# A change to a kernel

A Trainium2 kernel in raw Bass. Each change is traced through the code before it is run; then its result is given, and at the end why.

## The inputs

From the reference program:

~~~python
kernel_name = 'mk_adaln_d1_jaxref_r8_e18a4b'
~~~

The reference program's inputs, by name, type and shape:

~~~text
L0_attn_x: float32 [2, 1024, 256]
L0_attn_Wq: float32 [256, 256]
L0_attn_Wk: float32 [256, 256]
L0_attn_Wv: float32 [256, 256]
L0_attn_Wg1: float32 [256, 16]
L0_attn_Wg2: float32 [16, 256]
L0_attn_bg2: float32 [256]
L0_attn_Wgate: float32 [256, 256]
L0_attn_norm_w: float32 [16]
L0_attn_Wo: float32 [256, 256]
L0_ffn_gate_w: float32 [8, 256]
L0_ffn_expert_fc1: float32 [8, 176, 256]
L0_ffn_expert_fc2: float32 [8, 176, 256]
L0_ffn_expert_proj: float32 [8, 256, 176]
L0_ffn_shared_fc1: float32 [704, 256]
L0_ffn_shared_fc2: float32 [704, 256]
L0_ffn_shared_proj: float32 [256, 704]
L0_ffn_shared_gate_w: float32 [1, 256]
L0_c: float32 [2, 256]
L0_wmod: float32 [256, 1536]
~~~

## The kernel

This version passes the check below. Parts that the changes do not touch are left out, as marked.

~~~python
from contextlib import ExitStack
import concourse.bass as bass
from concourse import mybir
F32 = mybir.dt.float32
U32 = mybir.dt.uint32
U16 = mybir.dt.uint16
I32 = mybir.dt.int32
ALU = mybir.AluOpType
ACT = mybir.ActivationFunctionType
AX_X = mybir.AxisListType.X
P = 128
BATCH, SEQ, HID = 2, 1024, 256
# ... lines 13 to 23 left out
BPB = SEQ // BLK
# ... lines 25 to 29 left out
ESLOTS = 40
EGRP = 8
# ... lines 32 to 58 left out
    ring = [2]
# ... lines 60 to 140 left out
def free_dims(ap, dims):
    return bass.AP(ap.tensor, ap.offset, [list(ap.ap[0])] + [list(d) for d in dims])
def adaln_moe(nc, x, cT, wmod, wq, wk, wv, wg1, wg2, bg2, wgate, norm_w, wo,
              router, e_up, e_down, s_up, s_down, out):
    with ExitStack() as ctx:
# ... lines 146 to 153 left out
        ys_dram = nc.dram_tensor("ys_tokens", (TOPK * TOK, HID), F32, kind="Internal").ap()
# ... lines 155 to 276 left out
        row_u = sb("row_u", [P, ESLOTS], U32)
# ... lines 278 to 331 left out
        goal_ready, texp1_ready, odd_ready = sem("goal_ready"), sem("texp1_ready"), sem("odd_ready")
# ... lines 333 to 370 left out
        block = ctx.enter_context(nc.Block())
        @block.sync
        def _(sp):
            sp.dma_start(x_sb[:, 0:TPB, :], x[0:BLK, :].rearrange("(t p) c -> p t c", p=P)).then_inc(ld_x[0], 16)
            sp.dma_start(csb[:, :, :], cT).then_inc(ld_c, 16)
            sp.dma_start(wmod_sb[:, :, 0:2 * HID], wmod.rearrange("(k p) n -> p k n", p=P)[:, :, 0:2 * HID]
                         ).then_inc(ld_mod, 16)
            sp.wait_ge(zero_ready, 4)
            sp.dma_start(wg1_sb[:, :, 0:LOWR], wg1.rearrange("(k p) n -> p k n", p=P)).then_inc(ld_wg, 16)
            for j in range(NPAIR):
                sp.dma_start(wg2_sb[32 * j:32 * j + LOWR, :], wg2).then_inc(ld_wg, 16)
            for j in range(0, NPAIR, 2):
                sp.dma_start(wg2_sb[32 * j + LOWR:32 * j + LOWR + 1, :], bg2.rearrange("(a n) -> a n", a=1)
                             ).then_inc(ld_wg, 16)
            for w_sb, w, s in ((wgate_sb, wgate, ld_wgate), (wv_sb, wv, ld_wv), (wk_sb, wk, ld_wk),
                               (wq_sb, wq, ld_wq)):
                sp.dma_start(w_sb[:, :, :], w.rearrange("(k p) n -> p k n", p=P)).then_inc(s, 16)
            sp.dma_start(wmod_sb[:, :, 2 * HID:6 * HID], wmod.rearrange("(k p) n -> p k n", p=P)[:, :, 2 * HID:6 * HID]
                         ).then_inc(ld_modr, 16)
            for i in range(1, NBLK):
                sp.dma_start(x_sb[:, i * TPB:(i + 1) * TPB, :],
                             x[i * BLK:(i + 1) * BLK, :].rearrange("(t p) c -> p t c", p=P)).then_inc(ld_x[i], 16)
            sp.dma_start(wo_sb[:, :, :], wo.rearrange("(k p) n -> p k n", p=P)).then_inc(ld_wo, 16)
            for h in range(P // HEAD):
                sp.dma_start(nw_sb[h * HEAD:(h + 1) * HEAD, :],
                             norm_w.rearrange("(p a) -> p a", a=1)).then_inc(ld_wo, 16)
            sp.dma_start(rout_sb[:, :, 0:NROUT], router.rearrange("(k p) n -> p k n", p=P)).then_inc(ld_rout, 16)
            for k in range(KC):
                up_rows = s_up[k * P:(k + 1) * P, :].rearrange("p (a f) -> p a f", a=2)
                sp.dma_start(sup_sb[:, k, :, :], up_rows[:, :, 0:(FTS - 1) * P]).then_inc(ld_sh, 16)
                sp.dma_start(sup_tail[:, k, :].rearrange("p (a f) -> p a f", a=2),
                             up_rows[:, :, (FTS - 1) * P:FS]).then_inc(ld_sh, 16)
            sp.dma_start(sdn_sb[:, 0:FTS - 1, :],
                         s_down[0:(FTS - 1) * P, :].rearrange("(f p) n -> p f n", p=P)).then_inc(ld_sh, 16)
            for r in range(0, P, FTAIL):
                sp.dma_start(sdn_sb[r:r + FTAIL, FTS - 1, :], s_down[(FTS - 1) * P:FS, :]).then_inc(ld_sh, 16)
            sp.wait_ge(modf_ready, 1)
            for b in range(BATCH):
                for w, made in enumerate((mod_gain, mod_raw, mod_raw, mod_gain)):
                    p0 = 32 * w + 16 * b
                    sp.dma_start(mod_dram[b:b + 1, w * HID:(w + 1) * HID], made[p0:p0 + 1, :]).then_inc(mod_stored, 16)
            sp.wait_ge(mod_stored, 16 * 4 * BATCH)
            for b in range(BATCH):
                sp.dma_start(rows[:, b, :, :].rearrange("p w n -> p (w n)"),
                             mod_dram[b:b + 1, :].broadcast_to([P, 4 * HID])).then_inc(ld_rows, 16)
            sp.wait_ge(set_used, 2 * NBLK)
            for e in range(NE):
                sp.dma_start(eup[:, e, :, :], e_up[e].rearrange("(k p) n -> p k n", p=P)).then_inc(ld_ex, 16)
            sp.dma_start(edn[:, 0, :, :], e_down[:, 0:FE0, :].rearrange("e p n -> p e n")).then_inc(ld_ex, 16)
            sp.dma_start(edn[0:FE1, 1, :, :], e_down[:, FE0:FE, :].rearrange("e p n -> p e n")).then_inc(ld_ex, 16)
            sp.dma_start(edn_odd, e_down[:, FE1:FE, :].rearrange("e p n -> p e n")).then_inc(ld_ex, 16)
            sp.wait_ge(zero_ready, 7)
            for i in range(0, SPARE, TPB):
                r0 = NE * ESTRIDE + i * P
                sp.dma_start(xs_dram[r0:r0 + TPB * P, :].rearrange("(t p) c -> p t c", p=P),
                             zero_row.unsqueeze(1).broadcast_to([P, TPB, HX])).then_inc(xs_zero, 16)
            sp.wait_ge(end_ready, 1)
            rreg = [sp.alloc_register(f"row{u}") for u in range(EGRP)]
            sp.load(rreg, end_u[0:1, 0:NE])
            for r in rreg:
                end = sp.snap(r, min_val=0, max_val=XS_ROWS - P)
                sp.dma_start(xs_dram[bass.ds(end, P), :], zero_row).then_inc(xs_zero, 16)
            sp.wait_ge(row_ready, 1)
            sp.wait_ge(xs_zero, 16 * (SPARE // TPB + NE))
            sp.wait_ge(xs_ready, 16 * TOPK * NTILE)
            def load_planes(u):
                row = sp.snap(rreg[u], min_val=0, max_val=XS_ROWS - P)
                sp.dma_start_transpose(xp[:, u, :, :], xs_dram[bass.ds(row, P), 0:HID].bitcast(U16)).then_inc(ld_xp[u], 16)
            def load_words(u):
                row = sp.snap(rreg[u], min_val=0, max_val=XS_ROWS - P)
                sp.dma_start(xt_words[:, u // 2, u % 2, HID:HX], xs_dram[bass.ds(row, P), HID:HX]).then_inc(ld_xt[u // 2], 16)
            sp.load(rreg, row_u[0:1, 0:EGRP])
            for u in range(0, EGRP, EGRP // 2):
                for t in range(u, u + EGRP // 2):
                    load_planes(t)
            with sp.Fori(0, ESLOTS // EGRP - 1) as grp:
                sp.load(rreg, row_u[0:1, bass.ds(grp * EGRP + EGRP, EGRP)])
                for u in range(0, EGRP, 2):
                    sp.wait_ge(xT_ready, grp * EGRP + u + 2)
                    load_planes(u)
# ... lines 451 to 457 stand in the diff
                for k in range(TOPK):
                    r0 = k * TOK + q * BLK
                    sp.dma_start(yin[:, q, k, :, :], ys_dram[r0:r0 + BLK, :].rearrange("(t p) c -> p t c", p=P)
                                 ).then_inc(ld_y[q], 16)
            for t in range(NTILE):
                sp.wait_ge(comb_done, t + 1)
                sp.dma_start(out[t * P:(t + 1) * P, :], x_sb[:, t, :]).then_inc(out_stored[t % TPB], 16)
            for s in out_stored:
                sp.wait_ge(s, 16 * (NTILE // TPB))
        @block.gpsimd
        def _(pool):
            g = nc.gpsimd
            steps = Steps(pool, pool_step)
            g.memset(ones[:, :], 1.0).then_inc(ones_ready, 1)
            g.memset(wg1_sb[:, :, :], 0.0).then_inc(zero_ready, 1)
            g.memset(wg2_sb[:, :], 0.0).then_inc(zero_ready, 1)
            g.memset(rout_sb[:, :, :], 0.0).then_inc(zero_ready, 1)
            steps.did(g.memset(lr_bias[:, :], 0.0))
            g.memset(eps_c[:, :], EPS).then_inc(zero_ready, 1)
            steps.did(g.memset(ident[:, :], 0.0))
            steps.sync()
            g.affine_select(out=ident[:, :], in_=ident[:, :], compare_op=ALU.not_equal, fill=1.0,
                            base=0, pattern=[[-1, P]], channel_multiplier=1).then_inc(ident_ready, 1)
            for m in (tri, bd16, causal):
                steps.did(g.memset(m[:, :] if m is not causal else m[:, :, :], 1.0 if m is not bd16 else 1.0 / HEAD))
            steps.did(g.memset(rowreset[:, :, :], 1.0))
            steps.did(g.memset(esil[:, :, FE:ODD0], 0.0))
            steps.did(g.memset(resets[:, :], 1.0))
            steps.sync()
            steps.did(g.affine_select(out=tri[:, :], in_=tri[:, :], compare_op=ALU.is_gt, fill=0.0,
                                      base=0, pattern=[[1, P]], channel_multiplier=-1))
            bd_v = bd16[:, :].rearrange("p (h v) -> p h v", v=HEAD)
            steps.did(g.affine_select(out=bd_v, in_=bd_v, compare_op=ALU.is_ge, fill=0.0,
                                      base=0, pattern=[[-HEAD, P // HEAD], [0, HEAD]], channel_multiplier=1))
            steps.sync()
            steps.did(g.affine_select(out=bd_v, in_=bd_v, compare_op=ALU.is_ge, fill=0.0,
                                      base=HEAD - 1, pattern=[[HEAD, P // HEAD], [0, HEAD]], channel_multiplier=-1))
            for e in range(2):
                half = causal[CHUNK * e:CHUNK * (e + 1), :, :]
                steps.sync()
                steps.did(g.affine_select(out=half, in_=half, compare_op=ALU.is_ge, fill=0.0,
                                          base=0, pattern=[[0, 2 * NPAIR], [1, CHUNK]], channel_multiplier=-1))
            for j in range(0, NPAIR, 2):
                steps.sync()
                steps.did(g.affine_select(out=lr_bias[:, :], in_=lr_bias[:, :], compare_op=ALU.not_equal, fill=1.0,
                                          base=-(32 * j + LOWR), pattern=[[0, 1]], channel_multiplier=1))
            steps.sync()
            steps.did(g.memset(rowreset[:, :, 0:1], 0.0))
            steps.did(g.memset(resets[:, :].rearrange("p (c l) -> p c l", l=CHUNK)[:, :, 0:1], 0.0))
            steps.did(g.iota(iota_i[:, :], [[1, ESLOTS]], base=0, channel_multiplier=0))
            steps.did(g.iota(tok_i[:, :], [[P, NTILE]], base=-NOWHERE, channel_multiplier=1))
            steps.sync()
            steps.did(g.tensor_copy(h2tok[:, :, X_TOK], tok_i[:, :]))
            steps.did(g.memset(h2tok[:, :, X_TURN], float(TOK)))
            steps.did(g.memset(h2tok[:, :, X_NONE], 0.0))
            for b in range(BATCH):
                steps.did(g.memset(h2tok[:, b * (NTILE // BATCH):(b + 1) * (NTILE // BATCH), X_BATCH], float(b)))
            steps.sync()
            for j in range(NPAIR):
                q = slice(32 * j, 32 * j + 32)
                steps.did(g.tensor_scalar(pmask[q, :], bd16[q, 32 * j:32 * j + 32], float(HEAD), None, ALU.mult))
                steps.sync()
            g.tensor_scalar(qsel[:, :], pmask[:, :].rearrange("p (h v) -> p h v", v=HEAD)[:, :, 0], SCALE, None,
                            ALU.mult).then_inc(const_pool, 1)
            steps.did(g.memset(vpad_odd, 0.0))
            steps.sync()
            g.memset(vpad, 0.0).then_inc(zero_ready, 1)
            g.memset(atm, 0.0).then_inc(zero_ready, 1)
            steps.did(g.memset(decay[:, :, :, :], 0.0))
            steps.sync()
            def split_rows(b):
                pool.wait_ge(h2tok_ready, b + 1)
                words = xn2[:, :, :].bitcast(U16).rearrange("p t (c a) -> p t a c", a=2)
                g.tensor_copy(h2row[:, b * TPB:(b + 1) * TPB, 0:HID].bitcast(U16).rearrange("p t (a c) -> p t a c", a=2),
                              words).then_inc(planes_ready, 1)
            for s in range(NBLK + 1):
                def whole_queries(gr):
                    pool.wait_ge(qeo_ready, 4 * s + 2 * gr + 2)
                    g.tensor_tensor(qf[:, gr, :].rearrange("p (c l) -> p c l", c=CPB), qeo[:, gr, :, 0, :],
                                    qeo[:, gr, :, 1, :], ALU.add).then_inc(qf_ready, 1)
                if s >= 2:
                    split_rows(s - 2)
                if s < NBLK:
# ... lines 541 to 555 left out
                    first = 1 if s % BPB == 0 else 0
# ... lines 557 to 559 left out
                    if not first:
# ... lines 561 to 567 left out
            for hf in range(2):
# ... lines 569 to 573 left out
                for n in range(TOPK * NTH):
# ... lines 575 to 578 left out
                    g.indirect_dma_start(out=xs_dram, out_offset=bass.IndirectOffsetOnAxis(ap=pos_u[:, k, t:t + 1], axis=0),
                                         in_=h2row[:, t, :], in_offset=None).then_inc(xs_ready, 16)
            pool.wait_ge(texp1_ready, 1)
            def goals(q):
# ... lines 583 to 596 left out
                g.tensor_tensor(goal[:, at, :, :], turned[:, at, :, :], xt[:, at, :, X_TOK:X_BATCH + 1],
                                ALU.add).then_inc(goal_ready, 4)
                pool.wait_ge(goal_ready, 2 * q + 4)
# ... lines 600 to 602 left out
            def put_rows(q):
                for u in range(min(2, ETILES - 2 * q)):
                    i = 2 * q + u
                    pool.wait_ge(y_out, i + 1)
                    g.indirect_dma_start(out=ys_dram, out_offset=bass.IndirectOffsetOnAxis(ap=goal_u[:, i:i + 1], axis=0),
# ... lines 608 to 632 left out
        def _(act):
# ... lines 634 to 774 left out
                    fill(s, "second")
                    out_squares(b)
                    evac_router(h)
                if fills:
                    exp_ln_tables()
                if s + 1 < NBLK:
                    rstd_of(0, s + 2, 0)
                if h >= 0 and s < NBLK:
                    evac_h2T(h, (1,))
                if b >= 0:
                    out_rms(b)
                if h >= 0 and s < NBLK:
                    evac_router(h)
                if s + 1 < NBLK:
                    x_rows(s + 1)
                if s == NBLK:
                    sgate_exp(h)
                    weight_exps(0)
                if FILL.get((s, "norm")):
                    silu_tables()
                    fill(s, "norm")
                if s < NBLK:
                    if s == 0:
                        evac_mod_rows()
                    evac_v(s, 1)
                    if h >= 0:
                        act.wait_ge(planes_ready, h + 1)
                    for gr in range(KC):
                        wait_unit(act, ("KT", s, gr))
                        a.activation(ktok[:, :, gr, :], bank(("KT", s, gr))[:, :].rearrange("p (t c) -> p t c", t=TPB),
                                     ACT.Copy).then_inc(ktok_ready, 1)
                    if h >= 0:
                        sgate_exp(h)
                if s + 1 < NBLK:
                    evac_xT(s + 1)
                    evac_low_rank(s + 1)
                    z_abs(s + 1)
            fill(NBLK, "stats")
            exp_ln_tables()
            rstd_of(1, NBLK, NBLK - 1)
            silu_tables()
            fill(NBLK, "ln")
            evac_h2T(NBLK - 1)
            fill(NBLK, "transposed")
            evac_router(NBLK - 1)
            exp_ln_tables()
            sgate_exp(NBLK - 1)
            weight_exps(1)
            silu_tables()
            fill(NBLK, "top2")
            fill(NBLK, "scatter")
            def evac_rows(i, u):
                act.wait_ge(ld_xp[u], 16 * (i // EGRP + 1) if isinstance(i, int) else (i - u) * (16 // EGRP) + 16)
                a.activation(xT[:, u % XBUFS, :].bitcast(U16).rearrange("p (k n a) -> p a k n", k=KC, a=2),
                             xp[:, u, :, :].rearrange("p (a k) n -> p a k n", a=2), ACT.Copy).then_inc(xT_ready, 1)
            def evac_hT(q, w):
                act.wait_ge(hTp_full, q + 1)
                a.activation(hTe[:, w % 2, :], o_ps[w % 2][:, 0:3 * P], ACT.Copy).then_inc(hTe_ready, 1)
            def expert_silu(i, u):
                act.wait_ge(up_full, i + 1)
                a.activation(hidden(u), at_ps[2 + u % 2][:, 0:FE], ACT.Silu).then_inc(esilu_done, 1)
            act.wait_ge(texp_ready, 1)
            act.wait_ge(ld_ex, 16 * (NE + 3))
            ereg = [act.alloc_register(f"odd_expert{u}") for u in range(EGRP)]
            wreg = [act.alloc_register(f"word_row{u}") for u in range(EGRP)]
            def load_words(r, u):
                row = act.snap(wreg[r], min_val=0, max_val=XS_ROWS - P)
                act.dma_start(xt_words[:, u // 2, u % 2, HID:HX], xs_dram[bass.ds(row, P), HID:HX]).then_inc(ld_xt[u // 2], 16)
            act.wait_ge(row_ready, 1)
            act.wait_ge(xs_zero, 16 * (SPARE // TPB + NE))
            act.wait_ge(xs_ready, 16 * TOPK * NTILE)
            act.load(wreg, row_u[0:1, 0:EGRP])
            for u in range(EGRP // 2):
                load_words(u, u)
            def odd_rows(d, w, e):
                act.wait_ge(down_full, d)
                copy_odd_rows(w, e)
            def copy_odd_rows(w, e):
                a.activation(tail_odd[CHUNK:CHUNK + FE1, w, :], edn[0:FE1, 0, bass.ds(e, 1), :].rearrange("p a n -> p (a n)"),
                             ACT.Copy).then_inc(odd_ready, 1)
# ... lines 855 to 860 stand in the diff
                    for u in range(EGRP // 2, EGRP):
                        load_words(u, u)
                for u in range(tiles):
                    expert_silu(i0 + u, u)
                    if u % 2 == 0 and (u or not first):
                        evac_hT(2 * d0 + u // 2 - 1, (u // 2 - 1) % XPAIRS)
                    if u % 2:
                        if first:
                            copy_odd_rows(u // 2, e[u])
                        else:
# ... lines 871 to 876 stand in the diff
            group(ESLOTS - EGRP, (ESLOTS // 2 - XPAIRS) // 2, tiles=ETILES - ESLOTS + EGRP, last=True)
            evac_hT(EPAIRS - 1, XPAIRS - 1)
            for f in range(FTS):
                silu_up(act, a, NBLK - 1, f)
        def pick_experts(dve, v, steps, hf):
            tl = slice(hf * NTH, (hf + 1) * NTH)
            steps.did(v.tensor_copy(topf[:, :, tl], top8i[:, tl, 0:TOPK].rearrange("p t k -> p k t")))
            steps.sync()
            for k in range(TOPK):
                steps.did(v.tensor_tensor(onehot[hf][:, k, :, :], iota_f[:, 0:NE].unsqueeze(1).broadcast_to([P, NTH, NE]),
                                          topf[:, k, tl].unsqueeze(2).broadcast_to([P, NTH, NE]), ALU.is_equal))
            steps.sync()
            v.tensor_tensor(picked[hf], onehot[hf][:, 0, :, :], onehot[hf][:, 1, :, :], ALU.add).then_inc(picked_ready, 1)
            v.tensor_tensor(dlog[hf], logits[:, tl, 0:NE], top8[:, tl, 0:1].broadcast_to([P, NTH, NE]),
                            ALU.subtract).then_inc(dlog_ready, 1)
            v.tensor_tensor(dtop[:, tl, :], top8[:, tl, 0:TOPK], top8[:, tl, 0:1].broadcast_to([P, NTH, TOPK]),
                            ALU.subtract).then_inc(dlog_ready, 1)
            steps.did(v.tensor_scalar(h2tok[:, tl, X_EXP], topf[:, 1, tl], 1.0, None, ALU.add))
        def token_weights(dve, v, steps, hf):
            tl = slice(hf * NTH, (hf + 1) * NTH)
            dve.wait_ge(pexp_ready, hf + 1)
            steps.did(v.tensor_reduce(psum_p[:, tl], dlog[hf], AX_X, ALU.add))
            steps.sync()
            steps.did(v.reciprocal(prec[:, tl], psum_p[:, tl]))
            steps.sync()
            steps.did(v.tensor_tensor(pw[:, tl, :], pw[:, tl, :], prec[:, tl].unsqueeze(2).broadcast_to([P, NTH, TOPK]), ALU.mult))
            steps.sync()
            steps.did(v.tensor_copy(h2tok[:, tl, X_W0], pw[:, tl, 0]))
            steps.sync()
            v.tensor_tensor(h2tok[:, tl, X_DW], pw[:, tl, 1], pw[:, tl, 0], ALU.subtract).then_inc(weights_ready, 1)
        def copy_ranks(dve, v, hf, bank_):
            te = bank_[:, NTH * NE:2 * NTH * NE].rearrange("p (t e) -> p e t", t=NTH)
            v.tensor_copy(tot[hf], te).then_inc(rank_read, 1)
            v.tensor_copy(posf[hf], bank_[:, 0:NTH * NE].rearrange("p (t e) -> p t e", t=NTH)).then_inc(rank_read, 1)
        def positions(dve, v, steps, hf):
            dve.wait_ge(rank_read, 2 * hf + 2)
            tl = slice(hf * NTH, (hf + 1) * NTH)
            steps.did(v.tensor_tensor_scan(incl[hf].rearrange("p e t -> p (e t)"),
                                           rowreset[:, :, :].rearrange("p e t -> p (e t)"),
                                           tot[hf].rearrange("p e t -> p (e t)"), 0.0, ALU.mult, ALU.add))
            steps.sync()
            steps.did(v.tensor_tensor(base[hf], incl[hf], tot[hf], ALU.subtract))
            steps.sync()
            steps.did(v.tensor_tensor(base[hf], base[hf], ebase[:, :].unsqueeze(2).broadcast_to([P, NE, NTH]), ALU.add))
            steps.sync()
            steps.did(v.tensor_tensor(posf[hf], posf[hf], base[hf].rearrange("p e t -> p t e"), ALU.add))
            steps.did(v.tensor_tensor(ebase[:, :], ebase[:, :], incl[hf][:, :, NTH - 1], ALU.add))
            steps.sync()
            for k in range(TOPK):
                steps.did(v.tensor_tensor(pprod[hf], onehot[hf][:, k, :, :], posf[hf], ALU.mult))
                steps.sync()
                steps.did(v.tensor_reduce(pos[:, k, tl], pprod[hf], AX_X, ALU.add))
                steps.sync()
            v.tensor_copy(pos_u[:, :, tl], pos[:, :, tl]).then_inc(posu_ready, 1)
        def tile_tables(dve, v, steps):
            v.tensor_copy(end_u[:, :], ebase[:, :]).then_inc(end_ready, 1)
            steps.did(v.scalar_tensor_tensor(out=gap[:, :], in0=iota_f[:, 0:NE], scalar=-float(ESTRIDE), in1=ebase[:, :],
                                             op0=ALU.mult, op1=ALU.add))
            steps.sync()
            steps.did(v.tensor_scalar(cnt_i[:, :], gap[:, :], float(P - 1), None, ALU.add))
            steps.sync()
            steps.did(v.tensor_scalar(ntl_i[:, :], cnt_i[:, :], 7, None, ALU.arith_shift_right))
            steps.sync()
            steps.did(v.tensor_copy(ntl[:, :], ntl_i[:, :]))
            steps.sync()
            steps.did(v.tensor_tensor_scan(tend[:, :], ones[:, 0:NE], ntl[:, :], 0.0, ALU.mult, ALU.add))
            steps.did(v.tensor_scalar(gap[:, :], ntl[:, :], -float(P), float(ESTRIDE), ALU.mult, ALU.add))
            steps.sync()
            steps.did(v.tensor_tensor(tge[:, :, :], iota_f[:, :].unsqueeze(2).broadcast_to([P, ESLOTS, NE]),
                                      tend[:, :].unsqueeze(1).broadcast_to([P, ESLOTS, NE]), ALU.is_ge))
            steps.sync()
            steps.did(v.tensor_tensor(tgap[:, :, :], tge[:, :, :], gap[:, :].unsqueeze(1).broadcast_to([P, ESLOTS, NE]), ALU.mult))
            steps.did(v.tensor_reduce(texp[:, :], tge[:, :, :], AX_X, ALU.add))
            steps.sync()
            steps.did(v.tensor_reduce(row_at[:, :], tgap[:, :, :], AX_X, ALU.add))
            v.tensor_scalar(texp_u[:, :], texp[:, :], float(NE - 1), None, ALU.min).then_inc(texp_ready, 1)
            v.tensor_scalar(texp1[:, :], texp[:, :], 1.0, None, ALU.add).then_inc(texp1_ready, 1)
            steps.sync()
            steps.did(v.scalar_tensor_tensor(out=row_at[:, :], in0=iota_f[:, :], scalar=float(P), in1=row_at[:, :],
                                             op0=ALU.mult, op1=ALU.add))
            steps.sync()
            v.tensor_copy(row_u[:, :], row_at[:, :]).then_inc(row_ready, 1)
        @block.vector
        def _(dve):
# ... lines 961 to 1266 left out
            def row_gains(i, u):
                if u % 4 == 0 and (not isinstance(i, int) or i):
                    dve.wait_ge(y_out, i)
                dve.wait_ge(goal_ready, i + 2)
# ... lines 1271 to 1273 left out
            def evac_y(i0, d0, u):
                dve.wait_ge(down_full, d0 + u // 4 + 1)
                dve.wait_ge(gain_ready, i0 + u + 2 - u % 2)
# ... lines 1277 to 1280 left out
            def y_slot_free(i0, u):
                if not isinstance(i0, int) or i0:
                    dve.wait_ge(ys_stored[u], i0 * (16 // EGRP))
            def out_rows(i0, d0, u, tiles=4):
                for n in range(u, u + tiles):
                    y_slot_free(i0, n)
                    evac_y(i0, d0, n)
            def group(i0, q0, d0, tiles=EGRP, first=False):
                for u in range(0, tiles, 2):
                    expert_h(i0 + u, u)
                    if u + 1 < tiles:
                        expert_h(i0 + u + 1, u + 1)
                    if u == 4:
                        out_rows(i0, d0, 0)
                    elif u == 0 and not first:
                        out_rows(i0 - EGRP, d0 - XPAIRS // 2, 4)
                    elif u % 4 == 2:
                        row_gains(i0 + u - 2, u - 2)
                        row_gains(i0 + u, u)
            group(0, 0, 0, first=True)
# ... lines 1301 to 1371 left out
        def _(pe):
# ... lines 1373 to 1674 left out
            def up(i, u, e):
                pe.wait_ge(xT_ready, i + 1)
                at_least(pe, h_ready, i, -1)
                for k in range(KC):
                    ins = t_.matmul(at_ps[2 + u % 2][:, 0:2 * FE], xT[:, u % XBUFS, k * P:(k + 1) * P],
                                    eup[:, bass.ds(e, 1), k, :].rearrange("p a n -> p (a n)"), start=(k == 0), stop=(k == KC - 1))
# ... lines 1681 to 1690 left out
            def down(i, q, w, e, tiles=2):
# ... lines 1692 to 1698 left out
                for t in range(tiles):
                    main = edn_odd if t else edn[:, 0, :, :]
                    t_.matmul(result[t][:, c], hTe[:, w % 2, t * P:(t + 1) * P],
                              main[:, bass.ds(e[t], 1), :].rearrange("p a n -> p (a n)"),
                              start=(w % 2 == 0), stop=False, skip_group_check=True)
            def down_short(q, w, e, tiles=4):
# ... lines 1705 to 1710 left out
                for a in range(2):
                    c = slice(a * HID, a * HID + HID)
                    ins = t_.matmul(result[0][:, c], hTe[0:FE1, a, 2 * P:3 * P],
                                    edn[0:FE1, 1, bass.ds(e[2 * a], 1), :].rearrange("p a n -> p (a n)"),
# ... lines 1715 to 1720 left out
            def fetch_experts(i0):
                pe.load(ereg, texp_u[0:1, bass.ds(i0, EGRP)])
            eprev = [pe.alloc_register(f"expert_prev{u}") for u in range(4)]
            def group(i0, q0, before=None, tiles=EGRP, last=False):
                e = [pe.snap(r, min_val=0, max_val=NE - 1) for r in ereg]
                def pair_behind(step, u):
                    if u:
                        step(i0 + u - 2, q0 + u // 2 - 1, u // 2 - 1, e[u - 2:u])
                    elif before is not None:
                        step(i0 - 2, q0 - 1, XPAIRS - 1, before[2:4])
# ... lines 1731 to 1735 left out
                for u in range(0, tiles, 2):
                    up(i0 + u, u, e[u])
                    pair_behind(lambda i, q, w, _: hid_T(i, q, w), u)
                    if u + 1 < tiles:
                        up(i0 + u + 1, u + 1, e[u + 1])
                    if last and u + 2 >= tiles:
# ... lines 1742 to 1744 left out
                    if u == 0:
                        for r, v_ in zip(eprev, e[-4:]):
                            pe.reg_mov(r, v_)
                        if not last:
                            fetch_experts(i0 + EGRP)
# ... lines 1750 to 1760 left out
            group(ESLOTS - EGRP, ESLOTS // 2 - XPAIRS, before=previous(), tiles=ETILES - ESLOTS + EGRP, last=True)
# ... lines 1762 to 1798 left out
~~~

## The check

Each version is built for the chip and then run in the instruction-level simulator with its race detector on. The run must end, and the outputs must be finite and agree with the reference within bounds. A version can fail by a data race, a semaphore race, a deadlock, NaN or inf, wrong values, a read of memory that it has not written, or a refusal by the build. The simulator fills memory that was never written with NaN and refuses most reads of bytes that still belong to an earlier tile. The race detector takes semaphore waits and drains, with what follows from them, as order. Queue order serves between TensorE's matmuls and transposes, except in the row-tile case below; on another engine it does not order a compute instruction's write after an earlier compute instruction's read, whatever the distance. It also counts as data races, when nothing orders them, two engines on one PSUM bank and 32-partition quadrant, reads included; two matmuls from different row tiles of one tiling mode into one bank and quadrant; and two Pool instructions in which different Q7 cores both read or both write the same 16 partitions, the cores being counted from each operand's start partition. A wait on an engine's compute instruction covers its earlier compute instructions. Most reads of SBUF or PSUM bytes last written under another tensor's name are refused, padding included.

## Change 1, to the kernel above

~~~diff
--- before.py
+++ after.py
@@ -451,7 +451,6 @@
                     load_planes(u + 1)
                     sp.wait_ge(goal_ready, grp * EGRP + u + 2)
                     load_words(u)
-                    load_words(u + 1)
             for j, s in enumerate(ys_stored):
                 sp.wait_ge(s, 16 * len(range(j, ETILES, EGRP)))
             for q in range(NBLK):
@@ -855,6 +854,10 @@
             def group(i0, d0, tiles=EGRP, first=False, last=False):
                 act.load(ereg, texp_u[0:1, bass.ds(i0, EGRP)])
                 e = [act.snap(r, min_val=0, max_val=NE - 1) for r in ereg]
+                if not last:
+                    act.load(wreg, row_u[0:1, bass.ds(i0 + EGRP // 2, EGRP)])
+                else:
+                    act.load(wreg[0:EGRP // 2], row_u[0:1, bass.ds(i0 + EGRP // 2, EGRP // 2)])
                 if first:
                     for u in range(XBUFS - 1):
                         evac_rows(i0 + u, u)
@@ -871,6 +874,12 @@
                             odd_rows(d0 + u // 4 - 1, u // 2, e[u])
                     if not (last and u + XBUFS - 1 >= tiles):
                         evac_rows(i0 + u + XBUFS - 1, (u + XBUFS - 1) % EGRP)
+                    if u % 2 and not (first and u < 4) and not (last and u > 4):
+                        if u < 4:
+                            act.wait_ge(goal_ready, i0)
+                        else:
+                            act.wait_ge(goal_ready, i0 + u - 1 if u == 5 else i0 + 4)
+                        load_words(u, (u + EGRP // 2) % EGRP)
             group(0, 0, first=True)
             with act.Fori(1, ESLOTS // EGRP - 1) as grp:
                 group(grp * EGRP, grp * (XPAIRS // 2))
~~~

### Trace

1. Hunks in order.
   - SP `Fori`: `load_words(u + 1)` is removed. SP keeps `load_words(u)` for u = 0, 2, 4, 6 (slots 0, 2, 4, 6 of `xt_words`, semaphore `ld_xt[u // 2]`).
   - ACT `group` top: `act.load(wreg, row_u[i0+4 : i0+12])`, or four registers from `row_u[i0+4 : i0+8]` when `last`. This touches `wreg`.
   - ACT loop tail: for odd u, a wait on `goal_ready`, then `load_words(u, (u + 4) % 8)`. This touches slots 5, 7, 1, 3 and `ld_xt[2], [3], [0], [1]`.

2. Does every odd tile still get its words? `wreg[u]` holds `row_u[i0 + 4 + u]`.
   - First group, i0=0: u=5 gives row 9 to slot 1, and u=7 gives row 11 to slot 3.
   - Middle, i0=16: u=1 gives row 21 to slot 5, u=3 gives 23 to 7, u=5 gives 25 to 1, u=7 gives 27 to 3.
   - Last, i0=32: `row_u[36:40]`, so u=1 gives row 37 to slot 5 and u=3 gives 39 to 7; `u > 4` is skipped.
   - Tiles 9, 11, 13, ..., 39 are each loaded once, in slot n % 8. The largest full slice is i0=24, rows 28..35, inside `ESLOTS` = 40.

3. Are the slots free when overwritten? Slot 5 at u=1 last held tile i0-3 and slot 7 at u=3 tile i0-1; `wait_ge(goal_ready, i0)` covers both. Slots 1 and 3 at u=5, 7 held tiles i0+1 and i0+3; both waits come to i0+4. SP used `grp * EGRP + u + 2` for the same pairs, so these thresholds are no lower. Readers in the left-out lines of `goals` and `row_gains` cannot be checked, but the thresholds keep the old coverage.

4. Can two issuers confuse `ld_xt`? Each pair still gets 32 per round, 16 from SP and 16 from ACT. Either next-round load waits for `goal_ready` of the current round, which needs the full pair. The Pool wait on `ld_xt` is not printed; from the printed increments no mix of rounds appears.

5. Can ACT hang on `goal_ready`? At u=1, `expert_silu(i0+1, 1)` already stands behind `up`, which waits for `h_ready`. The DVE did `row_gains(i0 - 2, ...)` with its wait for i0 before `expert_h(i0, 0)`. At u=5 the goals of tiles i0..i0+3 need words loaded in the previous group, and the DVE needs the same goals at its u=2. No cycle shows; Pool's call order is left out.

6. What else reads `wreg`? Before `group(0, 0, first=True)` ACT executes `act.load(wreg, row_u[0:1, 0:EGRP])`, so `wreg[4..7]` are rows 4..7. `load_words(u, u)` for u=0..3 runs outside the group and is right. The loads for u=4..7 stand inside `if first:`, after the added load at the top. With i0=0 that load makes `wreg[u]` = `row_u[4 + u]`.

7. Could the snap keep the old value? `row = act.snap(wreg[r], ...)` is made inside `load_words`, at the call, after the reload in ACT's own program. So `load_words(4, 4)` fetches the words of `row_u[8]` into slot 4; 5, 6, 7 fetch `row_u[9]`, `[10]`, `[11]`. The planes in slots 4..7 come through SP's `rreg`, and are still tiles 4..7. Data and words disagree.

8. Consequence. `goal` adds `xt[..., X_TOK:X_BATCH + 1]`, so tiles 4..7 scatter to the tokens of tiles 8..11. Tiles 8..11 later get their own words (8 and 10 from SP, 9 and 11 from ACT) and scatter there too. The `ys_dram` rows for the assignments of tiles 4..7 receive no writer. `ys_dram` is `Internal`, shape `(TOPK * TOK, HID)`; no printed line fills it first. SP then reads all of it into `yin`, and never-written bytes are NaN.

9. Other readings of that failure. Tiles 4 and 8 may now scatter to the same rows, with only per-slot `ys_stored` waits printed, so an overlap report is possible. It depends on how data-dependent scatters are tracked. A left-out fill of `ys_dram` would leave finite wrong values. Bounds are not broken, since the words are real rows.

10. Weighing: the register clobber is certain on every schedule. The new waits and counts hold. The forecast is NaN carried from unwritten `ys_dram` rows into `out`; finite wrong values or a DRAM overlap report come next.

Verdict before the run: it produces NaN or inf (chance of passing: 4 in 100).

### Result

The version failed with a data race.

~~~text
RaceCondition: Single-core race (core 0)
WRITE(ys_tokens) without proper synchronization with prior op WRITE(ys_tokens) that updates ys_st0 to 16, but this WRITE only waited on ys_st0 >= 0. Both are SDMA packets (numbered per (queue, engine) ring, over the whole run, in the order their producers registered them): prior is packet #32 on SWDGE queue 0 (qPoolDynamic) engine 7; current is packet #37 on SWDGE queue 0 (qPoolDynamic) engine 0: different SDMA engines of one queue, and nothing but a waited semaphore orders packets across engines. Remedy: wait the earlier DMA's semaphore before issuing the later one, or keep every packet of on [cut]
Prior Instruction I-695 :  PL DMACopy out=[dt.float32@ys_tokens_set:[[256, 4096], [1, 256]]] in=[dt.float32@er_pos_set:[[1024, 128], [1, 256]], dt.uint32@goal_u_set:[[40, 128], [1, 1]], R[Pool_val_4095_693]] queue=qPoolDynamic mode=Copy oob_is_err=False cce_op=AluOpType.bypass single_packet=False ant_dge_precooked=False  update:S[ys_st0]+=16
Current Instruction I-727 :  PL DMACopy out=[dt.float32@ys_tokens_set:[[256, 4096], [1, 256]]] in=[dt.float32@h2T_set+256:[[2048, 128], [1, 256]], dt.uint32@goal_u_set+5:[[40, 128], [1, 1]], R[Pool_val_4095_725]] queue=qPoolDynamic mode=Copy oob_is_err=False cce_op=AluOpType.bypass single_packet=False ant_dge_precooked=False  update:S[ys_st5]+=16
~~~

## Trying a fix

Steps 6 to 8 found it. Prior I-695 scatters with `goal_u` column 0, tile 0; current I-727 with column 5, tile 5, whose slot got `row_u[9]`. Paired with tile 5's expert, those words likely choose wrong turns and rows. `wreg` must be reloaded only after the first loads.

~~~diff
--- before.py
+++ after.py
@@ -855,8 +855,4 @@
                 act.load(ereg, texp_u[0:1, bass.ds(i0, EGRP)])
                 e = [act.snap(r, min_val=0, max_val=NE - 1) for r in ereg]
-                if not last:
-                    act.load(wreg, row_u[0:1, bass.ds(i0 + EGRP // 2, EGRP)])
-                else:
-                    act.load(wreg[0:EGRP // 2], row_u[0:1, bass.ds(i0 + EGRP // 2, EGRP // 2)])
                 if first:
                     for u in range(XBUFS - 1):
@@ -864,4 +860,8 @@
                     for u in range(EGRP // 2, EGRP):
                         load_words(u, u)
+                if not last:
+                    act.load(wreg, row_u[0:1, bass.ds(i0 + EGRP // 2, EGRP)])
+                else:
+                    act.load(wreg[0:EGRP // 2], row_u[0:1, bass.ds(i0 + EGRP // 2, EGRP // 2)])
                 for u in range(tiles):
                     expert_silu(i0 + u, u)
~~~

Slots 4 to 7 now take rows 4 to 7, and the reload still precedes every in-loop use of `wreg`, so tiles and words agree and the scatters become disjoint. No instruction or count is added. The remaining risk is a fault hidden until now: a cycle through `goal_ready` if Pool's left-out order looks far ahead, or a left-out reader of `xt`. The printed waits keep the old coverage, so a pass is likely. Chance of passing: 84 in 100.

The patched version passed the check.

The run confirms that reloading `wreg` behind the first word loads removes the fault. Steps 6 and 7 found it; step 8, which the attempt also credits, followed it to the wrong failure. It does not show which wrong rows met, which the first cause rightly marks as likely, and the patched version was not run on a chip. The patch cures the fault: no order is added, and every load that the change moved to ACT stays there. Widening `for u in range(EGRP // 2):` ahead of `group(0, 0, first=True)` to all eight slots, and removing the loop over slots 4 to 7 inside `if first:`, is another way to mend it, which was not tried.

## Why change 1 failed

What decides is the rule that one queue does not order DMAs across engines, while a waited semaphore does; it stands in the message and in the Trainium skill's DMA page. The passing kernel also signals `ys_dram` scatters per slot, so distinct goals kept them apart. Before the change no reload of `wreg` stood ahead of `load_words(u, u)`. A chip would be harmed, because rows land at wrong goals whatever the order.

The trace in hindsight. Steps 6 and 7 found the clobber correctly. Step 8 went wrong in following it to NaN. It took tiles 4..7 to scatter to exactly the rows of tiles 8..11 and stated that the proper rows "receive no writer". The goal likely depends on the expert too: `texp1`, `X_EXP` and `X_TURN` in the printed code suggest that a tile's expert is set against its words, so other tiles' rows can be hit.

Step 9 named the overlap, for tiles 4 and 8, and step 10 ranked it below NaN. The printed order settles the ranking: `ys_dram` is read into `yin` only after all `ys_stored` waits, whereas two scatters collide while they are issued. Step 8's own claim, that two tiles share goals, already made repeated writes with only slot semaphores between them. Whether NaN would have followed is not shown by a run.

The slot, threshold and row counts of steps 2 to 4 hold, but step 4's split of 16 from SP and 16 from ACT is false for the first round, where ACT issues all eight word loads; the total of 32 per pair stands. The patched version keeps the new waits and counts and passes, so the check found no second fault behind the first.

To carry over. When a register reload is added or moved, check every later use of those registers, including first-trip code that indexed the old contents. When the wrong value feeds a scatter address, ask first whether two scatters now hit one row without a wait, before following the data to a later read.
